# A change to a kernel

A Trainium2 kernel in raw Bass. Each change is traced through the code before it is run; then its result is given, and at the end why.

## The inputs

From the reference program:

~~~python
kernel_name = 'mk_decoder_preln_d1_seqx_r4_8e77e9'
~~~

The reference program's inputs, by name, type and shape:

~~~text
x: float32 [32, 128, 512]
ctx_1024: float32 [32, 128, 256]
fside_BxSx2_0: float32 [32, 128, 2]
L0_attn_Wq: float32 [512, 512]
L0_attn_Wk: float32 [512, 512]
L0_attn_Wv: float32 [512, 512]
L0_attn_Wo: float32 [512, 512]
L0_xattn_Wq: float32 [512, 512]
L0_xattn_Wkv: float32 [256, 1024]
L0_xattn_Wout: float32 [512, 512]
L0_xattn_bout: float32 [512]
L0_ffn_wq_gate: int32 [1408, 512]
L0_ffn_s_gate: float32 [1408]
L0_ffn_wq_up: int32 [1408, 512]
L0_ffn_s_up: float32 [1408]
L0_ffn_wq_down: int32 [512, 1408]
L0_ffn_s_down: float32 [512]
~~~

## The kernel

This version passes the check below. Parts that the changes do not touch are left out, as marked.

~~~python
import math
from contextlib import ExitStack, contextmanager
import numpy as np
import concourse.bass as bass
from concourse import mybir
P = 128
B = 32
D = 512
KT = D // P
CD = 256
CKT = CD // P
H1, DK1 = 16, 32
H2, DK2 = 32, 16
HID = 1408
HT = HID // P
G = 4
TPB = 4
NBLK = B // TPB
EPS = 1e-5
ZERO_POINT = 128.0
NEG = -1.0e30
THETA = 10000.0
HALF = 4
MAGIC = 12582912.0
TWO_PI = 2.0 * math.pi
PI_A = 6.28125
PI_B = float(np.float32(np.round((TWO_PI - PI_A) * 2.0 ** 20) / 2.0 ** 20))
PI_C = float(np.float32(TWO_PI - PI_A - PI_B))
NCONST = 2 * DK1 + 2
# ... lines 30 to 42 left out
def build_decoder(nc, x, ctx_in, pos, consts, wq1, wk1, wv1, wo1, wq2, wkv2, wo2, bout,
                  wg, sg, wu, su, wd, sd, out, x2_dram):
    fp32, fp32r, i32 = mybir.dt.float32, mybir.dt.float32r, mybir.dt.int32
    ALU = mybir.AluOpType
    ACT = mybir.ActivationFunctionType
    AX = mybir.AxisListType.X
    es = ExitStack()
    with es:
        shared_f, shared = two_types(nc, es, "shared", [P, 6, KT * D], fp32, fp32r)
        ident = es.enter_context(nc.sbuf_tensor("ident", [P, P], fp32))
        mhalf = es.enter_context(nc.sbuf_tensor("mhalf", [P, TPB], fp32))
        low_flag = es.enter_context(nc.sbuf_tensor("low_flag", [1, 1], i32))
        ffn = ffn_head_layout(shared_f, shared, i32, wg, wu, wd)
        ffn["low_flag"] = low_flag
        ffn["x2_out"] = es.enter_context(nc.semaphore("x2_stored"))
        ffn["rows"] = [w.rearrange("(p a) n -> p (a n)", p=P) for w in (wg, wu, wd)]
        attention_phase(nc, fp32, fp32r, ALU, ACT, AX, x, ctx_in, pos, consts,
                        wq1, wk1, wv1, wo1, wq2, wkv2, wo2, bout, x2_dram, shared_f, shared, ident, mhalf, ffn)
        ffn_phase(nc, fp32, fp32r, i32, ALU, ACT, x2_dram, wg, sg, wu, su, wd, sd, out, ident, mhalf, ffn)
PIECES = [(kind, j, min(2, HT - j)) for j in range(0, HT, 2) for kind in "gud"]
HEAD = 3
TURNS = B - 5
STEP = HID * D // P // TURNS
WINDOW = HID * D // P - (TURNS - 1) * STEP
EXACT = 1024.0
def piece_source(n, wg, wu, wd):
    kind, j, m = PIECES[n]
    if kind == "d":
        return wd[j * P:(j + m) * P, :].rearrange("(k p) n -> p k n", p=P)
    return {"g": wg, "u": wu}[kind][:, j * P:(j + m) * P].rearrange("(k p) n -> p k n", p=P)
def piece_view(n, flat):
    kind, j, m = PIECES[n]
    return flat.rearrange("p (k n) -> p k n", k=m if kind == "d" else KT)
def two_types(nc, es, name, shape, fp32, fp32r):
    with ExitStack() as first:
        loaded = first.enter_context(nc.sbuf_tensor(f"{name}_loaded", shape, fp32))
    return loaded, es.enter_context(nc.sbuf_tensor(name, shape, fp32r))
def ffn_head_layout(shared_f, shared, i32, wg, wu, wd):
    half = KT * D // 2
    return {
        "xn": shared_f[:, 0, :].rearrange("p (s d) -> p s d", s=TPB),
        "zT_h": shared[:, 1, :].rearrange("p (k t) -> p k t", k=KT),
        "zT_l": shared[:, 2, :].rearrange("p (k t) -> p k t", k=KT),
        "hi": [piece_view(n, shared[:, 3 + n, 0:half]) for n in range(HEAD)],
        "lo": [piece_view(n, shared[:, 3 + n, half:2 * half]) for n in range(HEAD)],
        "raw": [piece_view(n, shared_f[:, 3 + n, half:2 * half].bitcast(i32)) for n in range(HEAD)],
        "source": [piece_source(n, wg, wu, wd) for n in range(HEAD)],
    }
def block_rows(ap, nb):
    first = nb * TPB
    return ap[bass.ds(first, TPB), :, :].rearrange("s p d -> p s d")
def attention_phase(nc, fp32, fp32r, ALU, ACT, AX, x, ctx_in, pos, consts,
                    wq1, wk1, wv1, wo1, wq2, wkv2, wo2, bout, x2_dram, shared_f, shared, ident, mhalf_c, ffn):
    es = ExitStack()
    with es:
        def sb(name, shape, dt=fp32):
            return es.enter_context(nc.sbuf_tensor(name, shape, dt))
        def sem(name):
            return es.enter_context(nc.semaphore(name))
        WSRC = [("q1", wq1, KT, D), ("k1", wk1, KT, D), ("v1", wv1, KT, D), ("kv2", wkv2, CKT, 2 * D),
                ("o1", wo1, KT, D), ("q2", wq2, KT, D), ("o2", wo2, KT, D)]
        WHI = {n: shared[:, 2 * i, :].rearrange("p (k m) -> p k m", k=KT) for i, (n, _, _, _) in enumerate(WSRC[:3])}
        WLO = {n: shared[:, 2 * i + 1, :].rearrange("p (k m) -> p k m", k=KT) for i, (n, _, _, _) in enumerate(WSRC[:3])}
        LOADED = {n: shared_f[:, 2 * i + 1, :].rearrange("p (k m) -> p k m", k=KT) for i, (n, _, _, _) in enumerate(WSRC[:3])}
# ... lines 107 to 109 left out
        cst = sb("cst", [P, NCONST])
        causal, ident_b = sb("causal", [P, G, P], mybir.dt.bfloat16), sb("ident_b", [P, P], mybir.dt.bfloat16)
        bout_b = sb("bout_b", [P, D])
        cos2 = sb("cos2", [P, B, DK2])
# ... lines 114 to 124 left out
        RA = {n: rope_buf[:, j, :] for j, n in enumerate(("q1", "k1", "q2", "k2"))}
        RB = {n: rope_buf[:, 4 + j % 2, :] for j, n in enumerate(("q1", "k1", "q2", "k2"))}
# ... lines 127 to 150 left out
        def whole(name):
            return LOADED[name][:, :, :]
        bank = [es.enter_context(nc.psum_tensor(f"bank{n}", [P, 512], fp32)) for n in range(8)]
        S = bank[0:G]
        PA, PB, PC, TC = bank[4:8]
        FZ = [S[0], S[1], PA, PC]
        w_in = {n: sem(f"w_{n}_loaded") for n, _, _, _ in WSRC}
        w_hi = sem("w_hi_ready")
        w_lo = sem("w_lo_ready")
        c_in, c_zero, c_ready = sem("const_loaded"), sem("const_zeroed"), sem("const_ready")
        pos_in, tab, tab_act = sem("pos_loaded"), sem("rotary_table"), sem("rotary_sin")
        x_in, xb_in, cx_in = sem("x_loaded"), sem("x_residual_loaded"), sem("ctx_loaded")
        mv_r = {n: sem(f"mean_var{n}_ready") for n in (1, 2)}
        ve_r = {n: sem(f"var_eps{n}_ready") for n in (1, 2)}
        rs_r = {n: sem(f"rough_rstd{n}_ready") for n in (1, 2)}
        z_r = {n: sem(f"z{n}_ready") for n in (1, 2)}
        zT_d = {n: sem(f"z{n}T_done") for n in (1, 2)}
        zT_hi = {n: sem(f"z{n}T_hi_ready") for n in (1, 2)}
        zT_lo = {n: sem(f"z{n}T_lo_ready") for n in (1, 2)}
        cxT_hi, cxT_lo = sem("ctxT_hi_ready"), sem("ctxT_lo_ready")
        NAMES = ("q1", "k1", "q2", "k2")
        pj = {n: sem(f"proj_{n}_done") for n in NAMES + ("v1", "v2", "o1", "o2")}
        ab = {n: sem(f"rope_{n}_products") for n in NAMES}
        rot = {n: sem(f"rope_{n}_ready") for n in NAMES}
        rT_d = {n: sem(f"{n}_transposed") for n in NAMES}
        rT_r = {n: sem(f"{n}T_ready") for n in NAMES}
        v1_r, v2_r = sem("v1_ready"), sem("v2_ready")
        s_done = {n: sem(f"scores{n}_done") for n in (1, 2)}
        nmax_r = {n: sem(f"nmax{n}_ready") for n in (1, 2)}
        p_r = {n: sem(f"prob{n}_ready") for n in (1, 2)}
        pT_d = {n: sem(f"prob{n}T_done") for n in (1, 2)}
        pTe_r = {n: sem(f"prob{n}T_even_ready") for n in (1, 2)}
        pTo_r = {n: sem(f"prob{n}T_odd_ready") for n in (1, 2)}
        av_d = {n: sem(f"attn_out{n}_done") for n in (1, 2)}
        ri_r = {n: sem(f"rinv{n}_ready") for n in (1, 2)}
        rb_r = {n: sem(f"rinv{n}_spread") for n in (1, 2)}
        ri_d = {n: sem(f"rinv{n}T_done") for n in (1, 2)}
        riT_r = {n: sem(f"rinv{n}T_ready") for n in (1, 2)}
        cn_r = {n: sem(f"ctxn{n}_ready") for n in (1, 2)}
        cn_hi = {n: sem(f"ctxn{n}_hi_ready") for n in (1, 2)}
        cn_lo = {n: sem(f"ctxn{n}_lo_ready") for n in (1, 2)}
        x1_r, x1b_r, x2_r, x2_out = sem("x1_ready"), sem("x1_bout_ready"), sem("x2_ready"), ffn["x2_out"]
        dstep = sem("vector_small_step")
        aggr = sem("vector_aggregates")
        f_xn, f_w = sem("ffn_x2_loaded"), [sem(f"ffn_piece{n}_loaded") for n in range(HEAD)]
        f_hi, f_lo = sem("ffn_piece_hi_ready"), sem("ffn_piece_lo_ready")
        f_mv, f_ve, f_rs, f_z = sem("ffn_mean_var_ready"), sem("ffn_var_eps_ready"), sem("ffn_rough_rstd_ready"), sem("ffn_z_ready")
        rng_in, rng_r = sem("range_window_loaded"), sem("range_window_reduced")
        rng_p, rng_row, rng_m, rng_flag = sem("range_partitions_ready"), sem("range_row_loaded"), sem("range_max_ready"), sem("low_flag_ready")
        f_zT, f_zTh, f_zTl = sem("ffn_zT_done"), sem("ffn_zT_hi_ready"), sem("ffn_zT_lo_ready")
        block = es.enter_context(nc.Block())
        def wait(eng, s, value):
            if not isinstance(value, int) or value > 0:
                eng.wait_ge(s, value)
        def is_first(q):
            return isinstance(q, int) and q == 0
        def kind(u):
            return int(u[0])
        def nth(u, q):
            return q if u == "1" else 2 * q + (u == "2b")
        def head(u, c, i):
            if u == "1":
                return G * i + c
            j, odd = 2 * (u == "2b") + i // 2, i % 2
            return 2 * (G * j + c) + odd
        ORDER = [w[0] for w in WSRC]
        EARLY, LATE = ORDER[:3], ORDER[3:]
        def schedule(turn, fori, before_last=None, after_last=None):
            turn(None, None, 0, 1, None)
            turn(0, None, 1, 2, None)
            turn(1, 0, 2, 3, None)
            turn(2, 1, 3, 4, 0)
            with fori(2, B - 3) as c:
                turn(c + 1, c, c + 2, c + 3, c - 1)
            turn(B - 2, B - 3, B - 1, None, B - 4)
            if before_last is not None:
                before_last()
            turn(B - 1, B - 2, None, None, B - 3)
            turn(None, B - 1, None, None, B - 2)
            if after_last is not None:
                after_last()
            turn(None, None, None, None, B - 1)
        @block.sync
        def _(sp):
# ... lines 235 to 242 left out
            def turn(sq, cq, nx, nz, oq):
                if sq is not None and cq is not None and not isinstance(sq, int):
                    sp.wait_ge(rng_r, cq - 1)
                    for n in range(3):
                        sp.dma_start(window[:, n, :], ffn["rows"][n][:, bass.ds((cq - 2) * STEP, WINDOW)]).then_inc(rng_in, 16)
                if sq is not None:
                    wait(sp, cxT_lo, sq)
                    sp.dma_start(cx[:, :, :], ctx_in[sq, :, :, :]).then_inc(cx_in, 16)
                    wait(sp, x1_r, sq)
                    sp.dma_start(xB[:, :], x[sq, :, :]).then_inc(xb_in, 16)
                if nz is not None:
                    sp.wait_ge(z_r[1], nz)
                    sp.dma_start(xA[:, :], x[nz, :, :]).then_inc(x_in, 16)
                if oq is not None:
                    sp.wait_ge(x2_r, oq + 1)
                    sp.dma_start(x2_dram[oq, :, :], x2[:, :]).then_inc(x2_out, 16)
            def load_ffn_head():
                sp.wait_ge(rng_p, 1)
                sp.dma_start(rng_line[:, :], rng_col[:, :]).then_inc(rng_row, 16)
                sp.wait_ge(pj["v1"], B)
                sp.wait_ge(x2_out, 16 * (B - 3))
                sp.dma_start(ffn["xn"], block_rows(x2_dram, 0)).then_inc(f_xn, 16)
                for n in range(HEAD):
                    sp.dma_start(ffn["raw"][n], ffn["source"][n]).then_inc(f_w[n], 16)
            schedule(turn, sp.Fori, before_last=load_ffn_head)
        @block.gpsimd
        def _(pool):
            pool.memset(ident[:, :], 0.0).then_inc(c_zero, 1)
            pool.memset(causal[:, :, :], 0.0).then_inc(c_zero, 1)
            pool.memset(ident_b[:, :], 0.0).then_inc(c_zero, 1)
            pool.memset(v2e[:, :, :, :], 0.0).then_inc(c_zero, 1)
            pool.memset(v2o[:, :, :, :], 0.0).then_inc(c_zero, 1)
            pool.memset(mhalf_c[:, :], -0.5).then_inc(c_zero, 1)
            pool.memset(one_c[:, :], 1.0).then_inc(c_zero, 1)
            pool.wait_ge(c_zero, 7)
            pool.affine_select(out=ident[:, :], in_=ident[:, :], compare_op=ALU.not_equal, fill=1.0,
                               base=0, pattern=[[-1, P]], channel_multiplier=1).then_inc(c_ready, 1)
            pool.affine_select(out=causal[:, :, :], in_=causal[:, :, :], compare_op=ALU.is_ge, fill=NEG,
                               base=0, pattern=[[0, G], [-1, P]], channel_multiplier=1).then_inc(c_ready, 1)
            pool.affine_select(out=ident_b[:, :], in_=ident_b[:, :], compare_op=ALU.not_equal, fill=1.0,
                               base=0, pattern=[[-1, P]], channel_multiplier=1).then_inc(c_ready, 1)
            def rough_rstd(n, q):
                pool.wait_ge(ve_r[n], q + 1)
                pool.tensor_tensor(r0[n][:, :], ve[n][:, :], mhalf_c[:, 0:1], ALU.pow).then_inc(rs_r[n], 1)
            def rope_sum(n, q):
                wait(pool, ab[n], q + 1)
                pool.tensor_tensor(RA[n][:, :], RA[n][:, :], RB[n][:, :], ALU.add).then_inc(rot[n], 1)
            def spread(n, q, r, tile, h, w):
                wait(pool, ri_d[n], q)
                pool.wait_ge(ri_r[n], q + 1)
                pool.tensor_tensor(tile[:, :, :], r[:, :].unsqueeze(2).to_broadcast([P, h, w]),
                                   one_c[:, :].unsqueeze(2).to_broadcast([P, h, w]), ALU.mult).then_inc(rb_r[n], 1)
            def split_ctx(q):
                pool.wait_ge(cx_in, 16 * (q + 1))
                wait(pool, pj["v2"], q)
                pool.tensor_tensor(cxT_h[:, :, :], cx[:, :, :], one_c[:, :].unsqueeze(2).to_broadcast([P, CKT, P]),
                                   ALU.mult).then_inc(cxT_hi, 1)
                pool.wait_ge(cxT_hi, q + 1)
                pool.tensor_tensor(cxT_l[:, :, :], cx[:, :, :], cxT_h[:, :, :], ALU.subtract).then_inc(cxT_lo, 1)
            def ctx_low(n, q):
                pool.wait_ge(cn_r[n], q + 1)
                pool.tensor_tensor(cn_l[:, :, :], cn[:, :, :], cn_h[:, :, :], ALU.subtract).then_inc(cn_lo[n], 1)
            def turn(sq, cq, nx, nz, oq):
                if is_first(nx):
                    rope_sum("q1", nx)
                    rope_sum("k1", nx)
                if is_first(sq):
                    split_ctx(sq)
                    rope_sum("q1", nx)
                    rope_sum("k2", sq)
                if oq is not None:
                    ctx_low(2, oq)
                if cq is not None:
# ... lines 316 to 332 left out
                    rope_sum("q1", nx)
                if sq is not None:
                    rough_rstd(2, sq)
                    if cq is not None:
                        rope_sum("k2", sq)
                if nx is not None and sq is not None:
                    rope_sum("k1", nx)
                if cq is not None:
                    spread(2, cq, rinv2, rbc2, H2, DK2)
            rough_rstd(1, 0)
            pool.wait_ge(c_in, 32)
            schedule(turn, pool.Fori)
        @block.tensor
        def _(pe):
            def transpose4(dst, src, k=KT):
                for j in range(k):
                    last = nc.tensor.transpose(dst[:, j * P:(j + 1) * P], src(j), ident[:, :])
                return last
            def project(dst, th, tl, name, k, cols=slice(0, D), lo_ready=None, fresh=False):
                hi, lo = WHI[name], WLO[name]
                if fresh:
                    pe.wait_ge(w_hi, ORDER.index(name) + 1)
                n = 0
                for a, w in ((th, hi), (th, lo), (tl, hi)):
                    if fresh and w is lo:
                        pe.wait_ge(w_lo, ORDER.index(name) + 1)
                    if a is tl and lo_ready is not None:
                        pe.wait_ge(*lo_ready)
                    for j in range(k):
                        last = nc.tensor.matmul(dst[:, :], a[:, j, :], w[:, j, cols],
                                                start=(n == 0), stop=(n == 3 * k - 1))
                        n += 1
                return last
            def scores1():
                for c in range(G):
                    nc.tensor.matmul(S[c][:, :], ident_b[:, :], causal[:, :, :].rearrange("p g k -> p (g k)"),
                                     start=True, stop=False, skip_group_check=True)
                for j in range(KT):
                    for c in range(G):
                        rows = slice(DK1 * c, DK1 * (c + 1))
                        last = nc.tensor.matmul(S[c][:, j * P:(j + 1) * P], qT1[rows, j, :], kT1[rows, j, :],
                                                start=False, stop=True, skip_group_check=True)
                last.then_inc(s_done[1], 1)
            def scores2(u):
                for i in range(2):
                    j = 2 * (u == "2b") + i
                    for g in range(G):
                        rows = slice(2 * DK2 * g, 2 * DK2 * (g + 1))
                        last = nc.tensor.matmul(S[g][:, 2 * P * i:2 * P * (i + 1)], qT2[rows, j, :],
                                                kT2[rows, j, :, :].rearrange("p e t -> p (e t)"),
                                                start=True, stop=True, skip_group_check=True)
                last.then_inc(s_done[2], 1)
            def transpose_prob(u, q):
                for c in range(G):
                    pe.wait_ge(p_r[kind(u)], G * nth(u, q) + c + 1)
                    transpose4(S[c], lambda i, c=c: prob[:, c, i, :]).then_inc(pT_d[kind(u)], 1)
            def collect(u, q):
                pe.wait_ge(pTe_r[kind(u)], 2 * nth(u, q) + 2)
                pe.wait_ge(pTo_r[kind(u)], 2 * nth(u, q) + 2)
            def attend1():
                for j in range(KT):
                    for c in range(G):
                        h = head("1", c, j)
                        last = nc.tensor.matmul(PC[DK1 * c:DK1 * (c + 1), j * P:(j + 1) * P], v1[:, DK1 * h:DK1 * (h + 1)],
                                                probT[:, c, j, :], start=True, stop=True, skip_group_check=True)
                last.then_inc(av_d[1], 1)
            def attend2(u):
                for i in range(2):
                    j = 2 * (u == "2b") + i
                    for odd, v in enumerate((v2e, v2o)):
                        for g in range(G):
                            last = nc.tensor.matmul(PB[2 * DK2 * g:2 * DK2 * (g + 1), j * P:(j + 1) * P],
                                                    v[:, G * j + g, :, :].rearrange("p a d -> p (a d)"), probT[:, g, 2 * i + odd, :],
                                                    start=(j == 0 and odd == 0), stop=(odd == 1), skip_group_check=True)
                last.then_inc(av_d[2], 1)
            def columns(t):
                return lambda j: t[:, j * P:(j + 1) * P]
            def transpose_z1(q):
                pe.wait_ge(z_r[1], q + 1)
                transpose4(PC, columns(z1)).then_inc(zT_d[1], 1)
            def project_q1(nx):
                pe.wait_ge(zT_hi[1], nx + 1)
                project(PA, z1T_h, z1T_l, "q1", KT, lo_ready=(zT_lo[1], nx + 1)).then_inc(pj["q1"], 1)
            def first_projections():
                pe.wait_ge(zT_hi[1], 1)
                project(PA, z1T_h, z1T_l, "q1", KT, lo_ready=(zT_lo[1], 1), fresh=True).then_inc(pj["q1"], 1)
                project(TC, z1T_h, z1T_l, "k1", KT, fresh=True).then_inc(pj["k1"], 1)
                pe.wait_ge(zT_lo[1], 1)
                project(PC, z1T_h, z1T_l, "v1", KT, fresh=True).then_inc(pj["v1"], 1)
                pe.wait_ge(rot["q1"], 1)
                transpose4(PA, columns(RA["q1"])).then_inc(rT_d["q1"], 1)
                pe.wait_ge(rot["k1"], 1)
                transpose4(TC, columns(RA["k1"])).then_inc(rT_d["k1"], 1)
            def turn(sq, cq, nx, nz, oq):
                has_s, has_c, has_n, has_o = sq is not None, cq is not None, nx is not None, oq is not None
                if is_first(nx):
                    first_projections()
                    return
                if has_o:
                    collect("2b", oq)
                if not (has_s or has_c or has_n):
                    transpose_ffn_head()
                    pe.wait_ge(rng_flag, 1)
                    ffn["some_low"] = pe.value_load(ffn["low_flag"][0:1, 0:1], min_val=0, max_val=1)
                if has_s:
                    pe.wait_ge(rT_r["q1"], sq + 1)
                    pe.wait_ge(rT_r["k1"], sq + 1)
                    scores1()
                if is_first(sq):
                    pe.wait_ge(v1_r, 1)
                    transpose_z1(1)
                    project_q1(nx)
                    pe.wait_ge(cxT_lo, 1)
                    project(PB, cxT_h, cxT_l, "kv2", CKT, slice(0, D), fresh=True).then_inc(pj["k2"], 1)
                if has_o:
                    attend2("2b")
                    pe.wait_ge(rb_r[2], oq + 1)
                    if has_c:
                        pe.wait_ge(zT_hi[2], cq + 1)
                        pe.wait_ge(zT_lo[2], cq + 1)
                    transpose4(TC, columns(rbc2[:, :, :].rearrange("p h d -> p (h d)"))).then_inc(ri_d[2], 1)
                if has_c:
                    pe.wait_ge(zT_hi[2], cq + 1)
                    project(PA, z2T_h, z2T_l, "q2", KT, lo_ready=(zT_lo[2], cq + 1), fresh=is_first(cq)).then_inc(pj["q2"], 1)
                if has_o:
                    pe.wait_ge(cn_r[2], oq + 1)
                    project(PB, cn_h, cn_l, "o2", KT, lo_ready=(cn_lo[2], oq + 1), fresh=is_first(oq)).then_inc(pj["o2"], 1)
                if has_c:
                    if has_o:
                        pe.wait_ge(riT_r[2], oq + 1)
                    project(TC, cxT_h, cxT_l, "kv2", CKT, slice(D, 2 * D)).then_inc(pj["v2"], 1)
                    pe.wait_ge(rot["q2"], cq + 1)
                    transpose4(PA, columns(RA["q2"])).then_inc(rT_d["q2"], 1)
                if has_s:
                    transpose_prob("1", sq)
                    pe.wait_ge(rb_r[1], sq + 1)
                    if has_c:
                        pe.wait_ge(v2_r, cq + 1)
                    transpose4(TC, columns(rbc1[:, :, :].rearrange("p h d -> p (h d)"))).then_inc(ri_d[1], 1)
                if has_s:
                    collect("1", sq)
                if has_c:
# ... lines 475 to 493 left out
                if has_s and has_c:
                    pe.wait_ge(cxT_lo, sq + 1)
                    pe.wait_ge(riT_r[1], sq + 1)
                    project(TC, cxT_h, cxT_l, "kv2", CKT, slice(0, D)).then_inc(pj["k2"], 1)
                if has_c:
                    collect("2a", cq)
                    scores2("2b")
                    if has_o:
                        pe.wait_ge(x2_r, oq + 1)
                    pe.wait_ge(v2_r, cq + 1)
                    attend2("2a")
                if has_n:
                    pe.wait_ge(rT_r["q1"], nx + 1)
                    project(PA, z1T_h, z1T_l, "k1", KT).then_inc(pj["k1"], 1)
                    if has_s:
                        pe.wait_ge(x1_r, sq + 1)
                    project(PC, z1T_h, z1T_l, "v1", KT).then_inc(pj["v1"], 1)
                if has_s:
                    pe.wait_ge(rot["k2"], sq + 1)
                    if is_first(sq):
                        pe.wait_ge(riT_r[1], 1)
                    transpose4(TC, columns(RA["k2"])).then_inc(rT_d["k2"], 1)
                if has_n:
                    pe.wait_ge(rot["k1"], nx + 1)
                    transpose4(PA, columns(RA["k1"])).then_inc(rT_d["k1"], 1)
                if has_c:
                    transpose_prob("2b", cq)
                if nz is not None:
                    pe.wait_ge(v1_r, nx + 1)
                    transpose_z1(nz)
                if has_s:
                    pe.wait_ge(z_r[2], sq + 1)
                    pe.wait_ge(rT_r["k2"], sq + 1)
                    transpose4(TC, columns(z2)).then_inc(zT_d[2], 1)
            def transpose_ffn_head():
                pe.wait_ge(f_z, 1)
                for k in range(KT):
                    for s in range(TPB):
                        last = nc.tensor.transpose(FZ[k][:, s * P:(s + 1) * P], ffn["xn"][:, s, k * P:(k + 1) * P], ident[:, :])
                    last.then_inc(f_zT, 1)
            pe.wait_ge(c_ready, 3)
            transpose_z1(0)
            schedule(turn, pe.Fori)
        @block.scalar
        def _(act):
            def split_high(names):
                for name in names:
                    act.wait_ge(w_in[name], 16)
                    nc.scalar.activation(WHI[name][:, :, :], whole(name), ACT.Copy).then_inc(w_hi, 1)
            def flat(t):
                return t[:, :, :].rearrange("p k t -> p (k t)")
            def z1T_high(q):
                act.wait_ge(zT_d[1], q + 1)
                nc.scalar.activation(flat(z1T_h), PC[:, :], ACT.Copy).then_inc(zT_hi[1], 1)
            def exponentials(u, q, banks=range(G)):
                rs = (rsum1, rsum2)[kind(u) - 1]
                if u != "2b" and 0 in banks:
                    wait(act, ri_r[kind(u)], q)
                for c in banks:
                    act.wait_ge(nmax_r[kind(u)], G * nth(u, q) + c + 1)
                    for i in range(G):
                        h = head(u, c, i)
                        last = nc.scalar.activation(prob[:, c, i, :], S[c][:, i * P:(i + 1) * P], ACT.Exp,
                                                    bias=nmax[:, c, i:i + 1], accum_out=rs[:, h:h + 1])
                    last.then_inc(p_r[kind(u)], 1)
            def odd_copies(u, q):
                for c in (1, 3):
                    act.wait_ge(pT_d[kind(u)], G * nth(u, q) + c + 1)
                    nc.scalar.activation(probT[:, c, :, :].rearrange("p g t -> p (g t)"), S[c][:, :], ACT.Copy).then_inc(pTo_r[kind(u)], 1)
            def turn(sq, cq, nx, nz, oq):
                has_s, has_c, has_n, has_o = sq is not None, cq is not None, nx is not None, oq is not None
                if not (has_s or has_c or has_n):
                    for k in range(KT):
                        act.wait_ge(f_zT, k + 1)
                        nc.scalar.activation(ffn["zT_h"][:, k, :], FZ[k][:, :], ACT.Copy).then_inc(f_zTh, 1)
                if has_s:
                    exponentials("1", sq, (0,))
                if has_o:
                    act.wait_ge(ri_d[2], oq + 1)
                    nc.scalar.activation(rT2[:, :], TC[:, :], ACT.Copy).then_inc(riT_r[2], 1)
                if has_s:
                    exponentials("1", sq, (1, 2, 3))
                if has_c:
                    act.wait_ge(pj["v2"], cq + 1)
                    v2p = TC[:, :].rearrange("p (g a d) -> p g a d", a=2, d=DK2)
                    nc.scalar.activation(v2e[:, :, 0, :], v2p[:, :, 0, :], ACT.Copy)
                    nc.scalar.activation(v2o[:, :, 1, :], v2p[:, :, 1, :], ACT.Copy).then_inc(v2_r, 1)
                    act.wait_ge(rT_d["q2"], cq + 1)
                    nc.scalar.activation(flat(qT2), PA[:, :], ACT.Copy).then_inc(rT_r["q2"], 1)
                if has_s:
                    odd_copies("1", sq)
                    act.wait_ge(ri_d[1], sq + 1)
                    nc.scalar.activation(rT1[:, :], TC[:, :], ACT.Copy).then_inc(riT_r[1], 1)
                if has_c:
                    exponentials("2a", cq)
                    odd_copies("2a", cq)
                if has_n:
                    act.wait_ge(rT_d["q1"], nx + 1)
                    nc.scalar.activation(flat(qT1), PA[:, :], ACT.Copy).then_inc(rT_r["q1"], 1)
                if is_first(sq):
                    split_high(LATE[2:])
                if has_c:
                    exponentials("2b", cq)
                if has_n:
                    act.wait_ge(pj["v1"], nx + 1)
                    nc.scalar.activation(v1[:, :], PC[:, :], ACT.Copy).then_inc(v1_r, 1)
                if has_n:
                    act.wait_ge(rT_d["k1"], nx + 1)
                    nc.scalar.activation(flat(kT1), (TC if is_first(nx) else PA)[:, :], ACT.Copy).then_inc(rT_r["k1"], 1)
                if is_first(nx):
                    nc.scalar.activation(tables[:, 1:2], mhalf_c[:, 0:1], ACT.Exp)
                if has_c:
                    odd_copies("2b", cq)
                if nz is not None:
                    z1T_high(nz)
                if has_s:
                    act.wait_ge(zT_d[2], sq + 1)
                    nc.scalar.activation(flat(z2T_h), TC[:, :], ACT.Copy).then_inc(zT_hi[2], 1)
            act.wait_ge(c_ready, 3)
            nc.scalar.activation(tables[:, 0:1], mhalf_c[:, 0:1], ACT.Sin)
            z1T_high(0)
            split_high(EARLY[:1])
            act.wait_ge(tab, 1)
            nc.scalar.activation(ang_s[:, :], ang_s[:, :], ACT.Sin).then_inc(tab_act, 1)
            nc.scalar.activation(ang_c[:, :], ang_c[:, :], ACT.Sin).then_inc(tab_act, 1)
            split_high(EARLY[1:])
            split_high(LATE[:2])
            def split_ffn_head():
                for n in range(HEAD):
                    act.wait_ge(f_w[n], 16)
                    nc.scalar.activation(ffn["hi"][n], ffn["raw"][n], ACT.Copy, bias=-ZERO_POINT).then_inc(f_hi, 1)
            schedule(turn, act.Fori, after_last=split_ffn_head)
        @block.vector
        def _(dve):
            small = {"n": 0, "base": 0}
            def link(ins):
                small["n"] += 1
                ins.then_inc(dstep, 1)
                dve.wait_ge(dstep, small["base"] + small["n"])
            def flat(t):
                return t[:, :, :].rearrange("p k t -> p (k t)")
            def statistics(n, tile, q):
                link(nc.vector.bn_stats(st[n][:, :], tile[:, :]))
                dve.sem_inc(aggr, 1)
                nc.vector.bn_aggr(mv[n][:, :], st[n][:, :]).then_inc(mv_r[n], 1)
                dve.wait_ge(mv_r[n], q + 1)
                nc.vector.tensor_scalar(ve[n][:, :], mv[n][:, 1:2], EPS, None, ALU.add).then_inc(ve_r[n], 1)
            def normalise(n, tile, z, q):
                t = nt[n]
                dve.wait_ge(rs_r[n], q + 1)
                link(nc.vector.scalar_tensor_tensor(out=t[:, 1:2], in0=r0[n][:, :], scalar=ve[n][:, :], in1=r0[n][:, :],
                                                    op0=ALU.mult, op1=ALU.mult))
                link(nc.vector.tensor_scalar(t[:, 2:3], t[:, 1:2], -0.5, 1.5, ALU.mult, ALU.add))
                link(nc.vector.tensor_tensor(t[:, 3:4], t[:, 2:3], r0[n][:, :], ALU.mult))
                wait(dve, zT_d[n], q)
                nc.vector.tensor_scalar(z[:, :], tile[:, :], mv[n][:, 0:1], t[:, 3:4], ALU.subtract, ALU.mult)\
                    .then_inc(z_r[n], 1)
            def rope(n, q, src, w, cos, sin, scale):
# ... lines 652 to 662 left out
                nc.vector.scalar_tensor_tensor(
                    out=RA[n][:, :].rearrange("p (h j) -> p h j", j=w), in0=src[:, :].rearrange("p (h j) -> p h j", j=w),
                    scalar=scale, in1=cos.to_broadcast([P, h, w]), op0=ALU.mult, op1=ALU.mult)
                last = nc.vector.scalar_tensor_tensor(
                    out=RB[n][:, :].rearrange("p (h j e) -> p h j e", j=w // 2, e=2),
                    in0=src[:, :].rearrange("p (h j e) -> p h j e", j=w // 2, e=2)[:, :, :, ::-1], scalar=scale,
                    in1=sin.rearrange("p o (j e) -> p o j e", e=2).to_broadcast([P, h, w // 2, 2]),
                    op0=ALU.mult, op1=ALU.mult)
                last.then_inc(ab[n], 1)
            def ffn_statistics():
                dve.wait_ge(f_xn, 16)
                for s in range(TPB):
                    last = nc.vector.bn_stats(fst[:, s, :], ffn["xn"][:, s, :])
                link(last)
                for s in range(TPB):
                    last = nc.vector.bn_aggr(fmv[:, s, :], fst[:, s, :])
                last.then_inc(f_mv, 1)
                dve.wait_ge(f_mv, 1)
                nc.vector.tensor_scalar(fve[:, :], fmv[:, :, 1], EPS, None, ALU.add).then_inc(f_ve, 1)
            def ffn_normalise():
                dve.wait_ge(f_rs, 1)
                link(nc.vector.tensor_tensor(fnt[:, 0, :], fve[:, :], fr0[:, :], ALU.mult))
                link(nc.vector.tensor_tensor(fnt[:, 1, :], fnt[:, 0, :], fr0[:, :], ALU.mult))
                link(nc.vector.tensor_scalar(fnt[:, 2, :], fnt[:, 1, :], -0.5, 1.5, ALU.mult, ALU.add))
                link(nc.vector.tensor_tensor(fnt[:, 3, :], fnt[:, 2, :], fr0[:, :], ALU.mult))
                for s in range(TPB):
                    last = nc.vector.tensor_scalar(ffn["xn"][:, s, :], ffn["xn"][:, s, :], fmv[:, s, 0:1], fnt[:, 3, s:s + 1],
                                                   ALU.subtract, ALU.mult)
                last.then_inc(f_z, 1)
            cos1, sin1 = cst[:, 0:DK1].unsqueeze(1), cst[:, DK1:2 * DK1].unsqueeze(1)
            even, odd = cst[:, 2 * DK1:2 * DK1 + 1], cst[:, 2 * DK1 + 1:2 * DK1 + 2]
            def normalise_ctx(n, src, r):
                nc.vector.tensor_tensor(flat(cn_h), src[:, :], r[:, :], ALU.mult).then_inc(cn_hi[n], 1)
                nc.vector.tensor_tensor(flat(cn), src[:, :], r[:, :], ALU.mult).then_inc(cn_r[n], 1)
            def low(dst, src, hi, s):
                nc.vector.tensor_tensor(flat(dst), src, flat(hi), ALU.subtract).then_inc(s, 1)
            def row_maxima(u, q, banks):
                for c in banks:
                    dve.wait_ge(s_done[kind(u)], nth(u, q) + 1)
                    nc.vector.tensor_reduce(out=nmax[:, c, :], in_=S[c][:, :].rearrange("p (g k) -> p g k", g=G),
                                            op=ALU.max, axis=AX, negate=True).then_inc(nmax_r[kind(u)], 1)
            def even_copies(u, q):
                for c in (0, 2):
                    dve.wait_ge(pT_d[kind(u)], G * nth(u, q) + c + 1)
                    nc.vector.tensor_copy(probT[:, c, :, :].rearrange("p g t -> p (g t)"), S[c][:, :]).then_inc(pTe_r[kind(u)], 1)
            def z1T_low(q):
                dve.wait_ge(zT_hi[1], q + 1)
                low(z1T_l, PC[:, :], z1T_h, zT_lo[1])
            def row_sums(q):
                dve.wait_ge(p_r[1], G * (q + 1))
                wait(dve, rb_r[1], q)
                nc.vector.reciprocal(rinv1[:, :], rsum1[:, :]).then_inc(ri_r[1], 1)
            def first_copies():
                row_sums(0)
                even_copies("1", 0)
            def axial(q):
                return cos2[:, bass.ds(q, 1), :], sin2[:, bass.ds(q, 1), :]
            def turn(sq, cq, nx, nz, oq):
                has_s, has_c, has_n, has_o = sq is not None, cq is not None, nx is not None, oq is not None
                in_loop = has_c and not isinstance(cq, int)
                if in_loop:
                    small["base"], small["n"] = small["n"] - 2 * LOOP_STEPS + LOOP_STEPS * cq, 0
                if not (has_s or has_c or has_n):
                    for k in range(KT):
# ... lines 727 to 789 left out
                if in_loop:
                    dve.wait_ge(rng_in, 48 * (cq - 1))
                    nc.vector.tensor_reduce(out=rng[:, bass.ds(cq - 2, 1)], in_=window[:, :, :].rearrange("p a n -> p (a n)"),
                                            op=ALU.max, axis=AX, apply_absolute_value=True).then_inc(rng_r, 1)
                if has_c and not has_s:
                    ffn_normalise()
# ... lines 796 to 815 left out
                if in_loop:
                    assert small["n"] == LOOP_STEPS
                    small["base"], small["n"] = 0, before["n"] + LOOP_STEPS * (B - 5)
            def split_low(names):
                for name in names:
                    dve.wait_ge(w_hi, ORDER.index(name) + 1)
                    nc.vector.tensor_tensor(WLO[name][:, :, :], whole(name), WHI[name][:, :, :], ALU.subtract)\
                        .then_inc(w_lo, 1)
            LOOP_STEPS = 8
# ... lines 825 to 841 left out
            def rotary_table():
                dve.wait_ge(tab_act, 2)
                flat_s = ang_s[:, :].rearrange("p (b j) -> p b j", b=B)
                flat_c = ang_c[:, :].rearrange("p (b j) -> p b j", b=B)
                c2 = cos2[:, :, :].rearrange("p b (j e) -> p b j e", e=2)
                s2 = sin2[:, :, :].rearrange("p b (j e) -> p b j e", e=2)
                nc.vector.tensor_copy(c2[:, :, :, 0], flat_c)
                nc.vector.tensor_copy(c2[:, :, :, 1], flat_c)
                nc.vector.tensor_scalar(s2[:, :, :, 0], flat_s, -1.0, None, ALU.mult)
                link(nc.vector.tensor_copy(s2[:, :, :, 1], flat_s))
# ... lines 852 to 862 left out
            def turns_of(a, b):
                before["n"] = small["n"]
                with dve.Fori(a, b) as c:
                    yield c
            def reduce_windows():
                dve.wait_ge(rng_r, TURNS + 1)
                nc.vector.tensor_reduce(out=rng_col[:, :], in_=rng[:, :], op=ALU.max, axis=AX).then_inc(rng_p, 1)
            def split_ffn_head():
                dve.wait_ge(rng_row, 16)
                nc.vector.tensor_reduce(out=rng_max[:, :], in_=rng_line[:, :], op=ALU.max, axis=AX).then_inc(rng_m, 1)
                dve.wait_ge(rng_m, 1)
                nc.vector.tensor_scalar(ffn["low_flag"][:, :], rng_max[:, :], EXACT, None, ALU.is_gt).then_inc(rng_flag, 1)
                for n in range(HEAD):
                    dve.wait_ge(f_hi, n + 1)
                    nc.vector.scalar_tensor_tensor(out=ffn["lo"][n], in0=ffn["raw"][n], scalar=ZERO_POINT, in1=ffn["hi"][n],
                                                   op0=ALU.subtract, op1=ALU.subtract).then_inc(f_lo, 1)
            dve.sem_inc(rng_r, 1)
            schedule(turn, turns_of, before_last=reduce_windows, after_last=split_ffn_head)
            dve.wait_ge(rng_flag, 1)
def ffn_phase(nc, fp32, fp32r, i32, ALU, ACT, x2_dram, wg, sg, wu, su, wd, sd, out, ident, mhalf, ffn):
    es = ExitStack()
    with es:
        def sb(name, shape, dt=fp32):
            return es.enter_context(nc.sbuf_tensor(name, shape, dt))
        def sem(name):
            return es.enter_context(nc.semaphore(name))
        T = TPB * P
# ... lines 890 to 908 left out
        bank = [es.enter_context(nc.psum_tensor(f"fbank{n}", [P, 512], fp32)) for n in range(8)]
        DN = bank[0:TPB]
        GT = [bank[4], bank[6]]
        UP = [bank[5], bank[7]]
        TZ = [bank[6], bank[7], bank[4], bank[5]]
# ... lines 914 to 922 left out
        rstd_r = sem("f_rstd_ready")
        dstep, aggr = sem("f_vector_small_step"), sem("f_vector_aggregates")
        block = es.enter_context(nc.Block())
        def wait(eng, s, value):
            if not isinstance(value, int) or value > 0:
                eng.wait_ge(s, value)
        def pieces_at(j):
            return range(3 * (j // 2 + 1), min(3 * (j // 2 + 2), len(PIECES))) if j % 2 == 0 else ()
        def schedule(program, fori):
            program(0, 1, True)
            with fori(1, NBLK - 1) as nb:
                program(nb, nb + 1, False)
            program(NBLK - 1, None, False)
        @block.sync
        def _(sp):
# ... lines 938 to 940 left out
            def load_pieces(a, b):
                for n in range(a, b):
                    sp.dma_start(raw[n], piece_source(n, wg, wu, wd)).then_inc(w_in[n], 16)
            load_pieces(HEAD, 3 * HEAD)
            sp.wait_ge(ffn["x2_out"], 16 * B)
            def program(nb, nx, first):
                wait(sp, stored, 16 * nb)
                sp.dma_start(xr[:, :, :], block_rows(x2_dram, nb)).then_inc(xr_in, 16)
                if nx is not None:
                    wait(sp, zT_d, KT * nb)
                    sp.dma_start(xn[:, :, :], block_rows(x2_dram, nx)).then_inc(xn_in, 16)
                if first:
                    load_pieces(3 * HEAD, len(PIECES))
                sp.wait_ge(y_r, TPB * (nb + 1))
                sp.dma_start(block_rows(out, nb), xr[:, :, :]).then_inc(stored, 16)
# ... lines 956 to 958 left out
        def _(pool):
            def rough_rstd(q):
                pool.wait_ge(ve_r, q + 1)
                pool.tensor_tensor(r0[:, :], ve[:, :], mhalf[:, :], ALU.pow).then_inc(rs_r, 1)
            def program(nb, nx, first):
                if nx is not None:
                    rough_rstd(nb)
                pool.wait_ge(xr_in, 16 * (nb + 1))
                for s in range(TPB):
                    pool.wait_ge(ys_r, TPB * nb + s + 1)
                    pool.tensor_tensor(xr[:, s, :], xr[:, s, :], ys[s % 2][:, :], ALU.add).then_inc(y_r, 1)
            schedule(program, pool.Fori)
        @block.tensor
        def _(pe):
            def hidden(dst, kind, j, nb, low):
                piece = 3 * (j // 2) + "gud".index(kind)
                wh, wl = hi[piece], lo[piece]
                cols = slice((j % 2) * P, (j % 2 + 1) * P)
                passes = ((wh, zT_h), (wl, zT_h), (wh, zT_l)) if low else ((wh, zT_h), (wh, zT_l))
                n = 0
                for w, z in passes:
                    if z is zT_l and j == 0:
                        wait(pe, zT_lr, KT * nb)
                    for k in range(KT):
                        last = nc.tensor.matmul(dst[:, :], w[:, k, cols], z[:, k, :], start=(n == 0),
                                                stop=(n == len(passes) * KT - 1))
                        n += 1
                return last
            def down(j, nb, low):
# ... lines 988 to 993 left out
                for s in range(TPB):
                    tok = slice(s * P, (s + 1) * P)
                    for n, (a, w) in enumerate(passes):
                        last = nc.tensor.matmul(DN[s][:, :], a[j % 2][:, tok], w[piece][:, j % 2, :], start=(j == 0 and n == 0),
                                                stop=(j == HT - 1 and n == len(passes) - 1))
                last.then_inc(dn_d, 1)
            def transpose_tile(k, nx):
                for s in range(TPB):
                    last = nc.tensor.transpose(TZ[k][:, s * P:(s + 1) * P], xn[:, s, k * P:(k + 1) * P], ident[:, :])
                last.then_inc(zT_d, 1)
            def program(nb, nx, first, low):
# ... lines 1005 to 1039 left out
            some_low = ffn["some_low"]
            for low in (False, True):
                with pe.If(some_low == 1 if low else some_low == 0):
                    program(0, 1, True, low)
                    with pe.Fori(1, NBLK - 1) as nb:
                        program(nb, nb + 1, False, low)
                    program(NBLK - 1, None, False, low)
        @block.scalar
        def _(act):
            def split_hi(n):
                act.wait_ge(w_in[n], 16)
                nc.scalar.activation(hi[n], raw[n], ACT.Copy, bias=-ZERO_POINT).then_inc(w_hi, 1)
            def zT_high(k, nb):
                act.wait_ge(zT_d, KT * nb + k + 1)
                nc.scalar.activation(zT_h[:, k, :], TZ[k][:, :], ACT.Copy).then_inc(zT_hr, 1)
            def program(nb, nx, first):
                for j in range(HT):
                    act.wait_ge(g_d, HT * nb + j + 1)
                    if j >= 2:
                        act.wait_ge(h_r, HT * nb + j - 1)
                    nc.scalar.activation(sil[j % 2][:, :], GT[j % 2][:, :], ACT.Silu, scale=sg_c[:, j:j + 1]).then_inc(sil_r, 1)
                    act.wait_ge(h_r, HT * nb + j + 1)
                    if j >= 2:
                        act.wait_ge(dn_d, HT * nb + j - 1)
                    else:
                        wait(act, dn_d, HT * nb)
                    nc.scalar.activation(h_h[j % 2][:, :], h[j % 2][:, :], ACT.Copy).then_inc(hh_r, 1)
                    if first:
                        for n in pieces_at(j):
                            split_hi(n)
                if nx is not None:
                    for k in range(KT):
                        zT_high(k, nb)
            act.wait_ge(cin, 48)
            schedule(program, act.Fori)
        @block.vector
        def _(dve):
            def split_lo(n):
                dve.wait_ge(w_hi, n - HEAD + 1)
                nc.vector.scalar_tensor_tensor(out=lo[n], in0=raw[n], scalar=ZERO_POINT, in1=hi[n],
                                               op0=ALU.subtract, op1=ALU.subtract).then_inc(w_lo, 1)
            NSTEP = 4
            def statistics(q):
                dve.wait_ge(xn_in, 16 * (q + 1))
                for s in range(TPB):
                    last = nc.vector.bn_stats(st[:, s, :], xn[:, s, :])
                last.then_inc(dstep, 1)
                dve.wait_ge(dstep, NSTEP * q + 1)
                dve.sem_inc(aggr, 1)
                for s in range(TPB):
                    last = nc.vector.bn_aggr(mv[:, s, :], st[:, s, :])
                last.then_inc(mv_r, 1)
                dve.wait_ge(mv_r, q + 1)
                nc.vector.tensor_scalar(ve[:, :], mv[:, :, 1], EPS, None, ALU.add).then_inc(ve_r, 1)
            def normalise(q):
                dve.wait_ge(rs_r, q + 1)
                nc.vector.tensor_tensor(nt[:, 0, :], ve[:, :], r0[:, :], ALU.mult).then_inc(dstep, 1)
                dve.wait_ge(dstep, NSTEP * q + 2)
                nc.vector.tensor_tensor(nt[:, 1, :], nt[:, 0, :], r0[:, :], ALU.mult).then_inc(dstep, 1)
                dve.wait_ge(dstep, NSTEP * q + 3)
                nc.vector.tensor_scalar(nt[:, 2, :], nt[:, 1, :], -0.5, 1.5, ALU.mult, ALU.add).then_inc(dstep, 1)
                dve.wait_ge(dstep, NSTEP * q + 4)
                nc.vector.tensor_tensor(nt[:, 3, :], nt[:, 2, :], r0[:, :], ALU.mult).then_inc(rstd_r, 1)
                dve.wait_ge(rstd_r, q + 1)
# ... lines 1104 to 1107 left out
            def zT_low(k, q):
                dve.wait_ge(zT_hr, KT * q + k + 1)
                nc.vector.tensor_tensor(zT_l[:, k, :], TZ[k][:, :], zT_h[:, k, :], ALU.subtract).then_inc(zT_lr, 1)
# ... lines 1111 to 1139 left out
def kernel(**inputs):
# ... lines 1141 to 1143 left out
    def c(v):
        return np.ascontiguousarray(v)
# ... lines 1146 to 1153 left out
    }
    nc = bacc.Bacc("TRN2", target_bir_lowering=False, num_devices=1)
    t = {n: nc.dram_tensor(f"in_{n}", v.shape, mybir.dt.from_np(v.dtype), kind="ExternalInput").ap() for n, v in arrays.items()}
    out = nc.dram_tensor("out", (B, P, D), mybir.dt.float32, kind="ExternalOutput").ap()
    x2_dram = nc.dram_tensor("x2_scratch", (B, P, D), mybir.dt.float32, kind="Internal").ap()
# ... lines 1159 to 1164 left out
~~~

## The check

Each version is built for the chip and then run in the instruction-level simulator with its race detector on. The run must end, and the outputs must be finite and agree with the reference within bounds. A version can fail by a data race, a semaphore race, a deadlock, NaN or inf, wrong values, a read of memory that it has not written, or a refusal by the build. The simulator fills memory that was never written with NaN and refuses most reads of bytes that still belong to an earlier tile.

## Change 1, to the kernel above

~~~diff
--- before.py
+++ after.py
@@ -190,7 +190,7 @@
         cn_hi = {n: sem(f"ctxn{n}_hi_ready") for n in (1, 2)}
         cn_lo = {n: sem(f"ctxn{n}_lo_ready") for n in (1, 2)}
         x1_r, x1b_r, x2_r, x2_out = sem("x1_ready"), sem("x1_bout_ready"), sem("x2_ready"), ffn["x2_out"]
-        dstep = sem("vector_small_step")
+        dstep, gate = sem("vector_small_step"), sem("tensor_gate")
         aggr = sem("vector_aggregates")
         f_xn, f_w = sem("ffn_x2_loaded"), [sem(f"ffn_piece{n}_loaded") for n in range(HEAD)]
         f_hi, f_lo = sem("ffn_piece_hi_ready"), sem("ffn_piece_lo_ready")
@@ -277,8 +277,12 @@
             pool.wait_ge(c_zero, 7)
             pool.affine_select(out=ident[:, :], in_=ident[:, :], compare_op=ALU.not_equal, fill=1.0,
                                base=0, pattern=[[-1, P]], channel_multiplier=1).then_inc(c_ready, 1)
-            pool.affine_select(out=causal[:, :, :], in_=causal[:, :, :], compare_op=ALU.is_ge, fill=NEG,
-                               base=0, pattern=[[0, G], [-1, P]], channel_multiplier=1).then_inc(c_ready, 1)
+            for r in range(G):
+                rows = slice(32 * r, 32 * (r + 1))
+                pool.wait_ge(c_ready, r + 1)
+                pool.affine_select(out=causal[rows, :, :], in_=causal[rows, :, :], compare_op=ALU.is_ge, fill=NEG,
+                                   base=0, pattern=[[32, G], [-1, P]], channel_multiplier=1).then_inc(c_ready, 1)
+            pool.wait_ge(c_ready, G + 1)
             pool.affine_select(out=ident_b[:, :], in_=ident_b[:, :], compare_op=ALU.not_equal, fill=1.0,
                                base=0, pattern=[[-1, P]], channel_multiplier=1).then_inc(c_ready, 1)
             def rough_rstd(n, q):
@@ -364,9 +368,11 @@
                         n += 1
                 return last
             def scores1():
-                for c in range(G):
-                    nc.tensor.matmul(S[c][:, :], ident_b[:, :], causal[:, :, :].rearrange("p g k -> p (g k)"),
-                                     start=True, stop=False, skip_group_check=True)
+                for j in range(G):
+                    for c in range(G):
+                        rows = slice(32 * c, 32 * (c + 1))
+                        nc.tensor.matmul(S[c][32 * j:32 * (j + 1), :], ident_b[rows, rows], causal[rows, j, :].unsqueeze(1).to_broadcast([32, G, P]),
+                                         start=True, stop=False, skip_group_check=True)
                 for j in range(KT):
                     for c in range(G):
                         rows = slice(DK1 * c, DK1 * (c + 1))
@@ -437,6 +443,7 @@
                 if has_s:
                     pe.wait_ge(rT_r["q1"], sq + 1)
                     pe.wait_ge(rT_r["k1"], sq + 1)
+                    pe.sem_inc(gate, 1)
                     scores1()
                 if is_first(sq):
                     pe.wait_ge(v1_r, 1)
@@ -531,7 +538,7 @@
                     for s in range(TPB):
                         last = nc.tensor.transpose(FZ[k][:, s * P:(s + 1) * P], ffn["xn"][:, s, k * P:(k + 1) * P], ident[:, :])
                     last.then_inc(f_zT, 1)
-            pe.wait_ge(c_ready, 3)
+            pe.wait_ge(c_ready, 6)
             transpose_z1(0)
             schedule(turn, pe.Fori)
         @block.scalar
@@ -609,7 +616,7 @@
                 if has_s:
                     act.wait_ge(zT_d[2], sq + 1)
                     nc.scalar.activation(flat(z2T_h), TC[:, :], ACT.Copy).then_inc(zT_hi[2], 1)
-            act.wait_ge(c_ready, 3)
+            act.wait_ge(c_ready, 6)
             nc.scalar.activation(tables[:, 0:1], mhalf_c[:, 0:1], ACT.Sin)
             z1T_high(0)
             split_high(EARLY[:1])
~~~

### Trace

1. The diff, in order.
   - Semaphores: `gate = sem("tensor_gate")` is added beside `dstep`.
   - Pool constants: one `affine_select` over `causal[:, :, :]` becomes four, over 32 partitions each, with pattern `[[32, G], [-1, P]]`. There is a `c_ready` wait before each and one before the `ident_b` select.
   - `scores1`: four mask matmuls (K=128, M=128, N=512) become sixteen (K=32, M=32, N=512) into `S[c][32*j:32*(j+1), :]`.
   - Tensor turn: `pe.sem_inc(gate, 1)` is placed before `scores1()`.
   - Tensor and scalar prologues: the wait on `c_ready` goes from 3 to 6.

2. Counts on `c_ready`. The select on `ident` raises it to 1.
   - r=0 waits for 1 and raises it to 2. r=1 waits for 2 and raises it to 3. r=2 waits for 3 and raises it to 4. r=3 waits for 4 and raises it to 5.
   - `pool.wait_ge(c_ready, G + 1)` waits for 5, and the `ident_b` select raises it to 6.
   - Only Pool increments this semaphore, and each wait needs every earlier increment, so no wait can be met by a different increment. Every wait is on an increment already issued ahead of it, so Pool cannot block itself.
   - PE and ACT wait for 6, which is the total.
   - The Vector prologue is partly left out; no printed Vector line waits on `c_ready`.

3. Are the zeros present when the selects read them? `pool.wait_ge(c_zero, 7)` needs all seven memsets to complete. Each new select reads and writes the same 32 partitions in place, and the four ranges 0-31, 32-63, 64-95 and 96-127 are disjoint. Together they cover `causal`. The skill's warning about Q7 cores not being ordered with each other concerns a read of partitions that a different core wrote. Here the only producer is the memset, and the `c_zero` wait closes it.

4. Contents of `causal`. The old value at (p, g, k) was 0 where p - k >= 0 and NEG elsewhere.
   - The new one, with p' counted from the start of the slice, is 0 where p' + 32g - k >= 0.
   - For r=0, g=0, p'=5, k=5 gives 0 and k=6 gives NEG. For r=3, g=2, p'=5, the limit is k=69, the row of query 69.
   - So slot j of any 32-row group holds mask rows 32j to 32j+31, and all four groups are copies.
   - Suspicion: would the channel term count absolute partitions? Then group r=3 would shift by 96 and the mask in bank 3 would be wrong. The Trainium skill does not say how the select counts channels. The operand carries a start address and a count of active channels, which fits a count from the operand's start, and `base=0` for all r is consistent only with that. This stays a residual risk rather than a shown fault.

5. Values of the mask matmul. The stationary operand is `ident_b[rows, rows]`, the diagonal block at 32c, which is a 32x32 identity. The moving operand is `causal[rows, j, :]`, repeated G times by `unsqueeze(1).to_broadcast([32, G, P])`.
   - Output partition 32j+m, column 128g+k, becomes `causal[32c+m, j, k]`, the mask row of query 32j+m.
   - For c=0, j=0: partitions 0-31 of bank 0. For c=2, j=1: partitions 32-63 of bank 2 get queries 32 to 63. For c=3, j=3: partitions 96-127 of bank 3.
   - All sixteen (bank, quadrant) pairs are written once, with the former values.

6. Operand legality. Both inputs start at partition 32c and span 32, the output starts at 32j, and all starts are 0, 32, 64 or 96. The array thus uses tile (32c, 32j), which the skill's TensorE page on row and column tiling describes. N is 4 x 128 = 512 fp32, exactly one bank. Both inputs are bf16. The moving operand has dimensions [32, 4, 128] while the output is [32, 512]; element counts agree, and a step of 0 is an ordinary step along the partition. Whether the builder compares dimension lists rather than counts is not shown by any printed matmul. No printed rule refuses it.

7. Accumulation bits. `start=True` now runs four times per bank. Does the one for j=1 clear what j=0 set? The skill's PSUM page gives the cleared region as the whole 2 KiB bank times the quadrants the matmul writes, so j=1 clears quadrant 1 only.
   - After j=3 every quadrant of bank c has its bits set on all 512 columns.
   - The QK matmuls then write `S[c][:, j*P:(j+1)*P]` with `start=False` over all 128 partitions and add onto the mask. For c=0, j=0, columns 0-127 in four quadrants have set bits; for c=3, j=3, columns 384-511 do too.
   - No quadrant is cleared after its product was added, because all masks precede all products. MATMULs complete in program order.

8. Row tiles sharing a bank. In the new code `rows` follows c and the bank is `S[c]`, so bank c receives row tile c only. Neighbours (j=0,c=0), (j=0,c=1) go to banks 0 and 1. From (j=0,c=3) to (j=1,c=0) the bank changes from 3 to 0. The products that follow use `qT1[rows, j, :]` with the same 32c, again into `S[c]`. The last mask (bank 3) is followed by a product in bank 0, row tile 0. Matching row tile and bank index closes this.

9. Order against ACT and DVE on the S banks. The earliest mask write now touches bank 0, quadrant 0, after the same waits.
   - sq=0: nothing used S before.
   - sq=1: the preceding turn's `collect("1", 0)` waits for both even and odd copies of S, values 2 and 2.
   - Middle turn: `collect("2b", oq)` waits `pTe_r[2]` and `pTo_r[2]` for 2(2oq+1)+2, all copies of the previous 2b. Exponentials precede their transposes through `p_r`.
   - sq=B-1=31: `collect("2b", 29)` does the same. In sq=2, cq=1, oq=0 it waits for 4.
   - The readers of the new scores wait on `s_done[1]`, attached to the last product, which completes after the masks.

10. `gate`. It is incremented once per turn with sq, 32 times, and no printed line waits for it. It sits between two waits and `scores1()` on PE. A sequencer increment can fire before engine work completes, yet nothing draws an order from it. The total of semaphores in the phase is a little over a hundred, under the 256 on the core, of which some are reserved.

11. PE reads of `ident_b` and `causal` follow the PE prologue wait for 6, so all four quarters and the last select are complete. ACT's first use of `mhalf_c` is covered by the same wait, since Pool passed `c_zero` 7 before any select.

12. Weighing. Semaphore counts close, bits are cleared by quadrant before any product, and each bank stays with one row tile. The riskiest new access is the sequence of `start=True` writes into four quadrants of one bank; the row slice tied to `S[c]` and the quadrant-wise clear close it. What remains is the channel origin of the partial selects and the builder's view of the broadcast moving operand. The forecast is a pass.

Verdict before the run: it passes the check (chance of passing: 83 in 100).

### Result

The version passed the check. It also gave the right result on a Trainium2 chip.

## Why change 1 passed

A near version failed with a data race:

~~~text
RaceCondition: Serialization hazard (Pool instruction with Q7 core 2 reading SBUF partitions 32-47 then Pool instruction with Q7 core 0 reading SBUF partitions 32-47): the earlier instruction is Pool instruction #13 and engine Pool is only synchronized with Pool instructions through #11 when the current instruction issues; two Q7 cores both reading, or both writing, the same 16 SBUF partitions at the same time can corrupt data and hang the Pool engine (seen on trn2 hardware). Make the Pool engine wait for the earlier instruction's completion before it issues the current one.
Earlier instruction:
[cut]
~~~

From that version to this one:

~~~diff
--- before.py
+++ after.py
@@ -280,6 +280,8 @@
             for r in range(G):
                 rows = slice(32 * r, 32 * (r + 1))
+                pool.wait_ge(c_ready, r + 1)
                 pool.affine_select(out=causal[rows, :, :], in_=causal[rows, :, :], compare_op=ALU.is_ge, fill=NEG,
                                    base=0, pattern=[[32, G], [-1, P]], channel_multiplier=1).then_inc(c_ready, 1)
+            pool.wait_ge(c_ready, G + 1)
             pool.affine_select(out=ident_b[:, :], in_=ident_b[:, :], compare_op=ALU.not_equal, fill=1.0,
                                base=0, pattern=[[-1, P]], channel_multiplier=1).then_inc(c_ready, 1)
~~~

The easiest place to break is the quartered mask select on Pool. The message's rule is that two Q7 cores that both read, or both write, the same 16 partitions at once can corrupt data and hang Pool. Cores count from the operand's start partition, so `causal[rows, :, :]` with r=1 has core 0 on partitions 32-47. A select over all 128 partitions, such as the one on `ident`, has core 2 there. They touch different tensors, but the partitions are shared.

The near version lacked both added waits. Its message names core 2, then core 0, on 32-47. The pair is the `ident` select and the r=1 select: the memsets read nothing, `ident` is the only earlier full-height select, and only r=1 puts core 0 on 32-47.

Here `pool.wait_ge(c_ready, r + 1)` asks for 2 before r=1, so `ident` and r=0 have completed. For r=2 and r=3 it asks for 3 and 4. `pool.wait_ge(c_ready, G + 1)` asks for 5 before `ident_b`, where core 6 returns to partitions 96-111 that core 0 served in r=3.

On PE, each `start=True` clears only the quadrants it writes (PSUM page), and row tile c writes only bank `S[c]`. The masks therefore survive until the products add to them.

The trace in hindsight. The forecast was right, but the trace missed the Pool core hazard. Step 2 recounts the new waits correctly (1, 2, 3, 4, 5, with a total of 6) without saying what they protect.

Step 3 is true of the zeros: the `c_zero` wait does order the selects after the memset that wrote `causal`. It stops at that read-after-write case. Value 7 covers only the memsets, not the later `ident` select, whose core 2 reads partitions 32-47, where r=1 puts core 0. The `c_ready` waits close that.

Steps 7 and 8 decided the PSUM side correctly. The right result settles step 4's doubt about the channel origin, which counts from the slice start, and step 6's doubt about the broadcast moving operand, which builds. Until then step 4 rested on an inference from `base=0`.

To carry over. When a full-height Pool instruction is split into partition slices that start above 0, recount which Q7 core serves each 16 partitions in it and its Pool neighbours, even on other tensors.
